# A change to a kernel

A Trainium2 kernel in raw Bass. Each change is traced through the code before it is run; then its result is given, and at the end why.

## The inputs

From the reference program:

~~~python
kernel_name = 'mk_seq_preln_d1_jaxref_r8_4b14d4'
_drawn_inputs = setup_inputs
def setup_inputs(seed: int=0):
    np.random.seed(seed)
    _w = jnp.asarray
    def _L0_attn_setup():
        import jax, jax.numpy as jnp
        import numpy as np
        HEADS = 16
        def _fm(t):
            return jax.nn.elu(t) + 1.0
        key = jax.random.key(seed)
        ks = jax.random.split(key, 9)
        B, N, D = (4, 1024, 128)
        s = 1.0 / np.sqrt(D)
        return {'x': jax.random.normal(ks[0], (B, N, D), dtype=jnp.float32), 'wq': jax.random.normal(ks[1], (D, D), dtype=jnp.float32) * s, 'bq': jnp.zeros((D,), dtype=jnp.float32), 'wk': jax.random.normal(ks[2], (D, D), dtype=jnp.float32) * s, 'bk': jnp.zeros((D,), dtype=jnp.float32), 'wv': jax.random.normal(ks[3], (D, D), dtype=jnp.float32) * s, 'bv': jnp.zeros((D,), dtype=jnp.float32), 'wo': jax.random.normal(ks[4], (D, D), dtype=jnp.float32) * s, 'bo': jnp.zeros((D,), dtype=jnp.float32)}
    _L0_attn_in = _L0_attn_setup()
    def _L0_ffn_setup():
        import jax, jax.numpy as jnp
        import numpy as np
        B, S, D, E, F = (2, 256, 128, 8, 512)
        key = jax.random.key(seed)
        ks = jax.random.split(key, 4)
        return {'hidden_states': jax.random.normal(ks[0], (B, S, D), dtype=jnp.float32), 'Wr': jax.random.normal(ks[1], (D, E), dtype=jnp.float32) * (1.0 / np.sqrt(D)), 'W1': jax.random.normal(ks[2], (E, D, F), dtype=jnp.float32) * (1.0 / np.sqrt(D)), 'b1': jnp.zeros((E, F), dtype=jnp.float32), 'W2': jax.random.normal(ks[3], (E, F, D), dtype=jnp.float32) * (1.0 / np.sqrt(F)), 'b2': jnp.zeros((E, D), dtype=jnp.float32)}
    _L0_ffn_in = _L0_ffn_setup()
    _d = {'L0_attn_x': _L0_attn_in['x'], 'L0_attn_wq': _L0_attn_in['wq'], 'L0_attn_bq': _L0_attn_in['bq'], 'L0_attn_wk': _L0_attn_in['wk'], 'L0_attn_bk': _L0_attn_in['bk'], 'L0_attn_wv': _L0_attn_in['wv'], 'L0_attn_bv': _L0_attn_in['bv'], 'L0_attn_wo': _L0_attn_in['wo'], 'L0_attn_bo': _L0_attn_in['bo'], 'L0_ffn_Wr': _L0_ffn_in['Wr'], 'L0_ffn_W1': _L0_ffn_in['W1'], 'L0_ffn_b1': _L0_ffn_in['b1'], 'L0_ffn_W2': _L0_ffn_in['W2'], 'L0_ffn_b2': _L0_ffn_in['b2']}
    _x0 = _d['L0_attn_x']
    _d['L0_attn_x'] = jax.random.normal(jax.random.fold_in(jax.random.key(seed), 1), (4, 512, 128), dtype=_x0.dtype)
    del _x0
    return _d
def setup_inputs(seed=0):
    import zlib
    import numpy as np
    out = dict(_drawn_inputs(seed))
    spreads = {'L0_attn_bq': (0.0, 2.0),
     'L0_attn_bk': (0.0, 2.0),
     'L0_attn_bv': (0.0, 0.1),
     'L0_attn_bo': (0.0, 0.1),
     'L0_ffn_b1': (0.0, 0.314),
     'L0_ffn_b2': (0.0, 0.1)}
    factors = {}
    for name, (base, spread) in spreads.items():
        noise = np.random.default_rng([zlib.crc32(name.encode()), seed]).standard_normal(out[name].shape)
        drawn = base * np.exp(spread * noise) if base else spread * noise
        out[name] = jnp.asarray(drawn.astype(out[name].dtype))
    for name, factor in factors.items():
        out[name] = (out[name] * factor).astype(out[name].dtype)
    return out
~~~

## The kernel

This version passes the check below.

~~~python
from contextlib import ExitStack
import concourse.bass as bass
from concourse import mybir
F32 = mybir.dt.float32
F16 = mybir.dt.float16
BF16 = mybir.dt.bfloat16
I32 = mybir.dt.int32
U32 = mybir.dt.uint32
ALU = mybir.AluOpType
ACT = mybir.ActivationFunctionType
AX_X = mybir.AxisListType.X
P = 128
HEADS = 16
LN_EPS = 1e-5
DEN_EPS = 1e-6
WARM_START = 14
WARM_ROUTING = 42
WARM_FIRST = 4
WARM_LAST = (3, 6, 10, 1, 3, 5)
VEC = 2
def preln_linear_attention_moe(nc, x, wq, bq, wk, bk, wv, bv, wo, bo, Wr, W1, b1, W2, b2, out):
    B, N, D = x.shape
    E, _, F = W1.shape
    assert D == P and N % P == 0 and F % P == 0
    J = N // P
    T = B * J
    TOK = B * N
    HD = D // HEADS
    FC = F // P
    SLOT_TILES = T + E - 1
    RING = 4
    W1_RING = 3
    SHIFT = 7
    PROB, NUMBER = D, D + 1
    TAIL = D + 4
    ROW = D + TAIL
    REGION = TOK + P
    NV = D + 1
    ND = D + HEADS
    CNT = J * E
    SKIP = 2 * TOK
    assert P == 1 << SHIFT
    with ExitStack() as ctx:
        def sb(name, shape, dt=F32):
            return ctx.enter_context(nc.sbuf_tensor(name, shape, dt))
        def ps(name, shape, dt=F32):
            return ctx.enter_context(nc.psum_tensor(name, shape, dt))
        def sem(name):
            return ctx.enter_context(nc.semaphore(name))
        rows_dram = nc.dram_tensor("routed_rows", [(E + 1) * REGION, ROW], F32, kind="Internal").ap()
        x_sb = sb("x_sb", [P, T, D])
        wq_sb = sb("wq_sb", [P, D])
        wkv_sb = sb("wkv_sb", [P, 2 * D])
        wo_sb = sb("wo_sb", [P, D])
        wr_sb = sb("wr_sb", [P, E])
        w1_sb = sb("w1_sb", [P, E, F])
        w2_sb = [sb(f"w2_sb{c}", [P, E, D]) for c in range(FC)]
        b1_rows = sb("b1_rows", [E * FC, P])
        b1_sb = sb("b1_sb", [P, E * FC])
        b2_sb = sb("b2_sb", [P, E * D])
        bias_in = sb("bias_in", [P, 4 * D])
        bias_b = sb("bias_b", [P, 4 * D])
        bias_hi = sb("bias_hi", [P, 4 * D], BF16)
        bias_rest = sb("bias_rest", [P, 4 * D])
        bias_mid = sb("bias_mid", [P, 4 * D], BF16)
        part_mask = sb("part_mask", [P, 1])
        part_step = sb("part_step", [P, 2])
        bias_rows = sb("bias_rows", [P, 4 * D], BF16)
        ident = sb("ident", [P, P])
        head_mask = sb("head_mask", [P, D])
        head_sel = sb("head_sel", [P, HEADS])
        before = sb("before", [P, P], F16)
        ones16 = sb("ones16", [P, P], F16)
        ones_bf = sb("ones_bf", [P, N], BF16)
        region = sb("region", [P, J, E])
        tile_row0 = sb("tile_row0", [P, SLOT_TILES])
        tile_no = sb("tile_no", [P, SLOT_TILES, E - 1])
        ones_e = sb("ones_e", [P, E])
        pad_rows = sb("pad_rows", [P, ROW])
        minus_half = sb("minus_half", [P, J])
        st1 = sb("st1", [P, T, 6])
        mv1 = sb("mv1", [P, T, 2])
        ve1 = sb("ve1", [P, T])
        nm1 = sb("nm1", [P, T])
        rs1 = sb("rs1", [P, T])
        nmr1 = sb("nmr1", [P, T])
        xn = sb("xn", [P, T, D])
        xnT = sb("xnT", [P, T, D])
        e_q = sb("e_q", [P, 2, N])
        qT = sb("qT", [P, B, N])
        e_k = sb("e_k", [P, 2 * J, D])
        k_sb = sb("k_sb", [P, T, D])
        v_sb = sb("v_sb", [P, T, NV])
        kvd = sb("kvd", [P, B, ND])
        den = sb("den", [P, T, HEADS])
        zed = sb("zed", [P, T, HEADS])
        sc = sb("sc", [P, T, D])
        scT = sb("scT", [P, T, D])
        st2 = sb("st2", [P, T, 6])
        mv2 = sb("mv2", [P, T, 2])
        ve2 = sb("ve2", [P, T])
        nm2 = sb("nm2", [P, T])
        rs2 = sb("rs2", [P, T])
        rows = sb("rows", [P, T, ROW])
        hT = sb("hT", [P, T, D])
        lmax = sb("lmax", [P, T])
        lm = sb("lm", [P, T, E])
        pick = sb("pick", [P, T, E])
        first = sb("first", [P, T])
        onehot = sb("onehot", [P, T, E], F16)
        total = sb("total", [P, B, E], F16)
        ex = sb("ex", [P, T, E])
        exsum = sb("exsum", [P, T])
        rk_m = sb("rk_m", [P, T, E])
        rank = sb("rank", [P, T])
        slot_at = sb("slot_at", [P, T], I32)
        count_up = sb("count_up", [P, E], I32)
        tiles_e = sb("tiles_e", [P, E], I32)
        tiles_incl = sb("tiles_incl", [P, E])
        past = sb("past", [P, SLOT_TILES, E - 1])
        tile_expert = sb("tile_expert", [P, SLOT_TILES + 1], I32)
        step_e = sb("step_e", [P, 2, E - 1])
        stepped = sb("stepped", [P, 2, SLOT_TILES, E - 1])
        stepped_n = sb("stepped_n", [P, 2, SLOT_TILES])
        start_own = sb("start_own", [P, SLOT_TILES])
        last_first = sb("last_first", [P, 1])
        tile_start = sb("tile_start", [P, SLOT_TILES + 1], I32)
        again = sb("again", [P, SLOT_TILES])
        skip_row = sb("skip_row", [P, SLOT_TILES], I32)
        part_no = sb("part_no", [P, 1])
        slot = sb("slot", [P, SLOT_TILES, ROW])
        tT = sb("tT", [P, RING, P])
        w1_st = sb("w1_st", [P, W1_RING, F])
        hid = sb("hid", [P, 2, FC, P])
        yb = sb("yb", [P, 2, D])
        pair23 = ps("bank23", [P, 2, 512])
        pair56 = ps("bank56", [P, 2, 512])
        bank = {i: ps(f"bank{i}", [P, 512]) for i in (0, 1, 4, 7)}
        bank |= {2: pair23[:, 0], 3: pair23[:, 1], 5: pair56[:, 0], 6: pair56[:, 1]}
        xnT_ps = bank[0]
        att_ps = bank[1]
        q_ps = bank[1]
        kv_ps = pair23[:].rearrange("p a (j c) -> p (a j) c", j=2)
        ks_ps = bank[4]
        hT_ps = bank[4]
        nd_ps = pair56[:].rearrange("p a (j c) -> p (a j) c", j=2)
        scT_ps = bank[7]
        lg_ps = bank[7][:, 0:J * E]
        rk_ps = bank[0][:, 0:J * E]
        b1_ps = bank[5]
        cnt_ps = bank[0]
        warm_ps = bank[2]
        tT_ps = [bank[0], bank[4]]
        hid_ps = [bank[2], bank[3]]
        y_ps = [bank[5], bank[6]]
        x_in = [sem(f"x_in{b}") for b in range(B)]
        wq_in, wkv_in, bias_in_s, wo_in, wr_in = sem("wq_in"), sem("wkv_in"), sem("bias_in_s"), sem("wo_in"), sem("wr_in")
        b1_in, b2_in, w1_in, w2_in = sem("b1_in"), sem("b2_in"), sem("w1_in"), sem("w2_in")
        pool_set, pool_const = sem("pool_set"), sem("pool_const")
        masks_s, xnv_s, dve_const, bias_ch, bias_done = sem("masks_s"), sem("xnv_s"), sem("dve_const"), sem("bias_ch"), sem("bias_done")
        st1_s, mv1_s, ve1_s, rs1_s, nmr1_s, xn_s = sem("st1_s"), sem("mv1_s"), sem("ve1_s"), sem("rs1_s"), sem("nmr1_s"), sem("xn_s")
        xnT_mm, xnT_s = sem("xnT_mm"), sem("xnT_s")
        q_mm, eq_s, q_s = sem("q_mm"), sem("eq_s"), sem("q_s")
        kv_mm, ek_s, k_s, v_s = sem("kv_mm"), sem("ek_s"), sem("k_s"), sem("v_s")
        ks_mm, kvd_s = sem("ks_mm"), sem("kvd_s")
        nd_mm, den_s, zed_s, sc_s = sem("nd_mm"), sem("den_s"), sem("zed_s"), sem("sc_s")
        scT_mm, scT_s = sem("scT_mm"), sem("scT_s")
        att_mm, x1_s = sem("att_mm"), sem("x1_s")
        st2_s, mv2_s, ve2_s, rs2_s, h_s = sem("st2_s"), sem("mv2_s"), sem("ve2_s"), sem("rs2_s"), sem("h_s")
        hT_mm, hT_s = sem("hT_mm"), sem("hT_s")
        lg_mm, lmax_s, lm_s, pick_s, first_s, onehot_s, total_s = (sem("lg_mm"), sem("lmax_s"), sem("lm_s"), sem("pick_s"),
                                                                  sem("first_s"), sem("onehot_s"), sem("total_s"))
        ex_s, exsum_s, prob_s = sem("ex_s"), sem("exsum_s"), sem("prob_s")
        rk_mm, rkm_s, rank_s, slot_at_s, number_s = sem("rk_mm"), sem("rkm_s"), sem("rank_s"), sem("slot_at_s"), sem("number_s")
        rows_out, pads_out = sem("rows_out"), sem("pads_out")
        cnt_mm, route_ch, tile_expert_s, tile_start_s = (sem("cnt_mm"), sem("route_ch"), sem("tile_expert_s"),
                                                         sem("tile_start_s"))
        b1_mm, b1_s = sem("b1_mm"), sem("b1_s")
        slot_in = [sem(f"slot_in{i}") for i in range(SLOT_TILES)]
        y_out = sem("y_out")
        tT_mm, tT_s, w1_s = sem("tT_mm"), sem("tT_s"), sem("w1_s")
        hid_mm, hid_s, y_mm, yb_s, y_s = sem("hid_mm"), sem("hid_s"), sem("y_mm"), sem("yb_s"), sem("y_s")
        block = ctx.enter_context(nc.Block())
        x_v = x.rearrange("b (p j) d -> b p j d", j=J)
        out_flat = out.rearrange("b n d -> (b n) d")
        def tiles(b):
            return slice(b * J, (b + 1) * J)
        def tile_values(engine, table, top):
            return nc.values_load_multi_w_load_instructions(
                table[0:1, 0:SLOT_TILES], engines=[engine], min_val=0, max_val=top,
                skip_runtime_bounds_check_because="sums of counts of tokens and tiles, which the shapes bound")[1]
        @block.sync
        def _(sp):
            sp.dma_start(x_sb[:, tiles(0), :], x_v[0]).then_inc(x_in[0], 16)
            sp.dma_start(x_sb[:, tiles(1), :], x_v[1]).then_inc(x_in[1], 16)
            for i, bias in enumerate((bq, bk, bv, bo)):
                sp.dma_start(bias_in[:, i * D:(i + 1) * D], bias.partition_broadcast(P)).then_inc(bias_in_s, 16)
            for b in range(2, B):
                sp.dma_start(x_sb[:, tiles(b), :], x_v[b]).then_inc(x_in[b], 16)
            sp.dma_start(wo_sb[:], wo).then_inc(wo_in, 16)
            sp.dma_start(wr_sb[:], Wr).then_inc(wr_in, 16)
            sp.dma_start(b1_rows[:], b1.rearrange("e (c p) -> (e c) p", p=P)).then_inc(b1_in, 16)
            for h in range(2):
                es = slice(h * E // 2, (h + 1) * E // 2)
                sp.dma_start(w1_sb[:, es, :], W1[es].rearrange("e d f -> d e f")).then_inc(w1_in, 16)
            for c in range(FC):
                sp.dma_start(w2_sb[c][:], W2[:, c * P:(c + 1) * P, :].rearrange("e p d -> p e d")).then_inc(w2_in, 16)
            sp.dma_start(b2_sb[:], b2.rearrange("e d -> (e d)").partition_broadcast(P)).then_inc(b2_in, 16)
            sp.wait_ge(number_s, 2)
            sp.dma_start(rows_dram.rearrange("(r n) c -> r n c", n=REGION)[0:E, REGION - P:, :].rearrange("r p c -> p r c"),
                         pad_rows[:].unsqueeze(1).broadcast_to([P, E, ROW])).then_inc(pads_out, 16)
            sp.wait_ge(tile_start_s, 1)
            at = tile_values(mybir.EngineType.SP, tile_start, (E + 1) * REGION - P)
            sp.wait_ge(pads_out, 16)
            sp.wait_ge(rows_out, 16 * T)
            for i in range(SLOT_TILES):
                sp.dma_start(slot[:, i, :], rows_dram[bass.ds(at[i], P), :]).then_inc(slot_in[i], 16)
            sp.wait_ge(y_out, 16 * SLOT_TILES)
        @block.gpsimd
        def _(pool):
            n = [0]
            def cleared(ins):
                n[0] += 1
                ins.then_inc(pool_set, 1)
                pool.wait_ge(pool_set, n[0])
            def select(t, pattern, cm, op, fill, base=0):
                return pool.affine_select(out=t, in_=t, compare_op=op, fill=fill, base=base, pattern=pattern,
                                          channel_multiplier=cm)
            cleared(pool.memset(ident[:], 0.0))
            select(ident[:], [[-1, P]], 1, ALU.not_equal, 1.0).then_inc(pool_const, 1)
            pool.memset(minus_half[:], -0.5).then_inc(pool_const, 1)
            cleared(pool.memset(part_mask[:], 1.0))
            select(part_mask[:], [[0, 1]], -1, ALU.is_ge, 0.0, base=2).then_inc(masks_s, 1)
            cleared(pool.memset(part_step[:], -1.0))
            select(part_step[:], [[-1, 2]], 1, ALU.is_ge, 0.0, base=-1).then_inc(masks_s, 1)
            def ln_scale(b, mv_s, mv, ve_s, ve, nm, rs_s, rs):
                pool.wait_ge(mv_s, J * (b + 1))
                pool.tensor_scalar(ve[:, tiles(b)], mv[:, tiles(b), 1], LN_EPS, None, ALU.add).then_inc(ve_s, 1)
                pool.tensor_scalar(nm[:, tiles(b)], mv[:, tiles(b), 0], -1.0, None, ALU.mult).then_inc(ve_s, 1)
                pool.wait_ge(ve_s, 2 * (b + 1))
                pool.tensor_tensor(rs[:, tiles(b)], ve[:, tiles(b)], minus_half[:], ALU.pow).then_inc(rs_s, 1)
                pool.wait_ge(rs_s, b + 1)
            def ln1(b):
                ln_scale(b, mv1_s, mv1, ve1_s, ve1, nm1, rs1_s, rs1)
                pool.tensor_tensor(nmr1[:, tiles(b)], nm1[:, tiles(b)], rs1[:, tiles(b)], ALU.mult).then_inc(nmr1_s, 1)
            def ln2(b):
                if b == B - 1:
                    pool.wait_ge(ve2_s, 2 * (b + 1))
                    pool.tensor_tensor(rs2[:, tiles(b)], ve2[:, tiles(b)], minus_half[:], ALU.pow).then_inc(rs2_s, 1)
                    return
                ln_scale(b, mv2_s, mv2, ve2_s, ve2, nm2, rs2_s, rs2)
                for t in range(b * J, (b + 1) * J):
                    pool.tensor_scalar(rows[:, t, 0:D], rows[:, t, D:2 * D], nm2[:, t:t + 1], rs2[:, t:t + 1],
                                       ALU.add, ALU.mult).then_inc(h_s, 1)
            def scatter_rows(b):
                pool.wait_ge(slot_at_s, b + 1)
                pool.wait_ge(prob_s, b + 1)
                pool.wait_ge(h_s, J * (b + 1))
                for t in range(b * J, (b + 1) * J):
                    pool.indirect_dma_start(
                        out=rows_dram, out_offset=bass.IndirectOffsetOnAxis(ap=slot_at[:, t:t + 1].bitcast(U32), axis=0),
                        in_=rows[:, t, :], in_offset=None, bounds_check=(E + 1) * REGION - 1, oob_is_err=False)\
                        .then_inc(rows_out, 16)
            def scatter_output(i):
                pool.wait_ge(y_s, i + 1)
                pool.indirect_dma_start(
                    out=out_flat,
                    out_offset=bass.IndirectOffsetOnAxis(ap=slot[:, i, D + NUMBER:D + NUMBER + 1].bitcast(U32), axis=0),
                    in_=slot[:, i, D:2 * D], in_offset=None, bounds_check=TOK - 1, oob_is_err=False)\
                    .then_inc(y_out, 16)
            ln1(0)
            cleared(pool.memset(head_mask[:], 1.0))
            hm = head_mask[:].rearrange("p (h e) -> p h e", e=HD)
            cleared(select(hm, [[-HD, HEADS], [0, HD]], 1, ALU.is_ge, 0.0))
            cleared(select(hm, [[HD, HEADS], [0, HD]], -1, ALU.is_ge, 0.0, base=HD - 1))
            cleared(pool.memset(head_sel[:], 1.0))
            cleared(select(head_sel[:], [[-HD, HEADS]], 1, ALU.is_ge, 0.0))
            select(head_sel[:], [[HD, HEADS]], -1, ALU.is_ge, 0.0, base=HD - 1).then_inc(pool_const, 1)
            ln1(1)
            cleared(pool.memset(before[:], 1.0))
            select(before[:], [[1, P]], -1, ALU.is_gt, 0.0).then_inc(pool_const, 1)
            pool.iota(region[:], pattern=[[0, J], [-1, E]], base=E, channel_multiplier=0,
                      allow_small_or_imprecise_dtypes=True).then_inc(pool_const, 1)
            ln1(2)
            ln1(3)
            pool.wait_ge(dve_const, 6)
            pool.iota(rows[:, :, D + NUMBER].bitcast(I32), pattern=[[N, B], [1, J]], base=0, channel_multiplier=J)\
                .then_inc(number_s, 1)
            pool.iota(pad_rows[:, D + NUMBER:D + NUMBER + 1].bitcast(I32), pattern=[[0, 1]], base=SKIP,
                      channel_multiplier=0).then_inc(number_s, 1)
            pool.iota(tile_row0[:], pattern=[[P, SLOT_TILES]], base=E * REGION, channel_multiplier=0,
                      allow_small_or_imprecise_dtypes=True).then_inc(pool_const, 1)
            pool.iota(part_no[:], pattern=[[0, 1]], base=0, channel_multiplier=1,
                      allow_small_or_imprecise_dtypes=True).then_inc(pool_const, 1)
            pool.iota(tile_no[:], pattern=[[1, SLOT_TILES], [0, E - 1]], base=0, channel_multiplier=0,
                      allow_small_or_imprecise_dtypes=True).then_inc(pool_const, 1)
            pool.wait_ge(number_s, 1)
            ln2(0)
            ln2(1)
            scatter_rows(0)
            ln2(2)
            scatter_rows(1)
            ln2(3)
            scatter_rows(2)
            scatter_rows(3)
            for i in range(SLOT_TILES):
                scatter_output(i)
        @block.scalar
        def _(act):
            act.dma_start(wq_sb[:], wq).then_inc(wq_in, 16)
            act.dma_start(wkv_sb[:, 0:D], wk).then_inc(wkv_in, 16)
            act.dma_start(wkv_sb[:, D:2 * D], wv).then_inc(wkv_in, 16)
            act.preload_act_table(ACT.Exp)
            def normalise(b):
                act.wait_ge(x_in[b], 16)
                act.wait_ge(nmr1_s, b + 1)
                for t in range(b * J, (b + 1) * J - (VEC if b == 0 else 0)):
                    act.activation(xn[:, t, :], x_sb[:, t, :], ACT.Identity, bias=nmr1[:, t:t + 1],
                                   scale=rs1[:, t:t + 1]).then_inc(xn_s, 1)
            def copy_xnT(b):
                act.wait_ge(xnT_mm, b + 1)
                act.copy(xnT[:, tiles(b), :], xnT_ps[:].rearrange("p (j d) -> p j d", j=J)).then_inc(xnT_s, 1)
            def exp_q(b):
                act.wait_ge(q_mm, b + 1)
                act.activation(e_q[:, b % 2, :], q_ps[:], ACT.Exp, bias=-1.0).then_inc(eq_s, 1)
            def exp_k_copy_v(b):
                for h in range(2):
                    act.wait_ge(kv_mm, 2 * b + h + 1)
                    ts = slice(b * J + 2 * h, b * J + 2 * h + 2)
                    kv = kv_ps[:, 2 * h:2 * h + 2, :]
                    es = slice(b % 2 * J + 2 * h, b % 2 * J + 2 * h + 2)
                    act.activation(e_k[:, es, :], kv[:, :, 0:D], ACT.Exp, bias=-1.0).then_inc(ek_s, 1)
                    act.copy(v_sb[:, ts, 0:D], kv[:, :, D:2 * D]).then_inc(v_s, 1)
            def copy_scT(b):
                act.wait_ge(scT_mm, b + 1)
                act.copy(scT[:, tiles(b), :], scT_ps[:].rearrange("p (j d) -> p j d", j=J)).then_inc(scT_s, 1)
            def copy_hT(b):
                act.wait_ge(hT_mm, b + 1)
                act.copy(hT[:, tiles(b), :], hT_ps[:].rearrange("p (j d) -> p j d", j=J)).then_inc(hT_s, 1)
            def exp_logits(b):
                act.wait_ge(lm_s, b + 1)
                act.activation(ex[:, tiles(b), :], lm[:, tiles(b), :], ACT.Exp).then_inc(ex_s, 1)
            normalise(0)
            for s in range(B + 2):
                if s < B:
                    copy_xnT(s)
                    if s + 1 < B:
                        normalise(s + 1)
                if 3 <= s <= B:
                    exp_logits(s - 3)
                if s < B:
                    exp_q(s)
                    exp_k_copy_v(s)
                if 1 <= s <= B:
                    copy_scT(s - 1)
                if s >= 2:
                    copy_hT(s - 2)
                if s == B:
                    exp_logits(s - 2)
            exp_logits(B - 1)
            act.wait_ge(b1_mm, 1)
            act.copy(b1_sb[:], b1_ps[:, 0:E * FC]).then_inc(b1_s, 1)
            act.preload_act_table(ACT.Gelu)
            act.wait_ge(tile_expert_s, 1)
            expert = tile_values(mybir.EngineType.Activation, tile_expert, E - 1)
            def copy_tT(i):
                act.wait_ge(tT_mm, i + 1)
                act.copy(tT[:, i % RING, :], tT_ps[i % 2][:, 0:P]).then_inc(tT_s, 1)
            def gelu(i):
                act.wait_ge(hid_mm, i + 1)
                for c in range(FC):
                    act.activation(hid[:, i % 2, c, :], hid_ps[i % 2][:, c * P:(c + 1) * P], ACT.Gelu,
                                   bias=b1_sb[:, bass.ds(expert[i] * FC + c, 1)]).then_inc(hid_s, 1)
            copy_tT(0)
            copy_tT(1)
            gelu(0)
            for i in range(SLOT_TILES):
                if i + 2 < SLOT_TILES:
                    copy_tT(i + 2)
                if i + 1 < SLOT_TILES:
                    gelu(i + 1)
        @block.vector
        def _(dve):
            dve.memset(ones_bf[:], 1.0).then_inc(dve_const, 1)
            dve.memset(ones16[:], 1.0).then_inc(dve_const, 1)
            dve.memset(ones_e[:], 1.0).then_inc(dve_const, 1)
            dve.memset(v_sb[:, :, D:NV], 1.0).then_inc(dve_const, 1)
            dve.memset(rows[:, :, 2 * D:ROW], 0.0).then_inc(dve_const, 1)
            dve.memset(pad_rows[:], 0.0).then_inc(dve_const, 1)
            def moments(t0, src, st_s, st, mv_s, mv):
                for t in range(t0, t0 + J):
                    dve.bn_stats(st[:, t, :], src[:, t, :]).then_inc(st_s, 1)
                for t in range(t0, t0 + J):
                    dve.wait_ge(st_s, t + 1)
                    dve.bn_aggr(mv[:, t, :], st[:, t, :]).then_inc(mv_s, 1)
            def moments1(b):
                dve.wait_ge(x_in[b], 16)
                moments(b * J, x_sb, st1_s, st1, mv1_s, mv1)
            def bias_parts():
                c = [0]
                def step(ins):
                    c[0] += 1
                    ins.then_inc(bias_ch, 1)
                    dve.wait_ge(bias_ch, c[0])
                dve.wait_ge(bias_in_s, 64)
                dve.wait_ge(masks_s, 2)
                dve.tensor_scalar(bias_b[:, 2 * D:], bias_in[:, 2 * D:], part_mask[:], None, ALU.mult)\
                    .then_inc(bias_ch, 1)
                c[0] += 1
                step(dve.tensor_scalar(bias_b[:, 0:2 * D], bias_in[:, 0:2 * D], 1.0, part_mask[:], ALU.add, ALU.mult))
                step(dve.tensor_copy(bias_hi[:], bias_b[:]))
                step(dve.scalar_tensor_tensor(out=bias_rest[:], in0=bias_hi[:], scalar=part_step[:, 0:1],
                                              in1=bias_b[:], op0=ALU.mult, op1=ALU.add))
                step(dve.tensor_copy(bias_mid[:], bias_rest[:]))
                dve.scalar_tensor_tensor(out=bias_rows[:], in0=bias_mid[:], scalar=part_step[:, 1:2],
                                         in1=bias_rest[:], op0=ALU.mult, op1=ALU.add).then_inc(bias_done, 1)
            def feature_q(b):
                dve.wait_ge(eq_s, b + 1)
                dve.scalar_tensor_tensor(out=qT[:, b, :], in0=e_q[:, b % 2, :], scalar=1.0, in1=q_ps[:], op0=ALU.min,
                                         op1=ALU.max).then_inc(q_s, 1)
            def feature_k(b):
                for h in range(2):
                    ts = slice(b * J + 2 * h, b * J + 2 * h + 2)
                    es = slice(b % 2 * J + 2 * h, b % 2 * J + 2 * h + 2)
                    kv = kv_ps[:, 2 * h:2 * h + 2, :]
                    dve.wait_ge(v_s, 2 * b + h + 1)
                    dve.scalar_tensor_tensor(out=k_sb[:, ts, :], in0=e_k[:, es, :], scalar=1.0, in1=kv[:, :, 0:D],
                                             op0=ALU.min, op1=ALU.max).then_inc(k_s, 1)
            def head_blocks(b):
                dve.wait_ge(ks_mm, b + 1)
                if b == 0:
                    dve.wait_ge(pool_const, 3)
                dve.tensor_tensor(kvd[:, b, 0:D], ks_ps[:, 0:D], head_mask[:], ALU.mult).then_inc(kvd_s, 1)
                dve.tensor_scalar(kvd[:, b, D:ND], head_sel[:], ks_ps[:, D:NV], None, ALU.mult).then_inc(kvd_s, 1)
            def attend(b):
                dve.wait_ge(nd_mm, b + 1)
                dve.tensor_scalar(den[:, tiles(b), :], nd_ps[:, :, D:ND], DEN_EPS, None, ALU.add).then_inc(den_s, 1)
                dve.wait_ge(den_s, b + 1)
                dve.reciprocal(zed[:, tiles(b), :], den[:, tiles(b), :]).then_inc(zed_s, 1)
                dve.wait_ge(zed_s, b + 1)
                dve.tensor_tensor(sc[:, tiles(b), :].rearrange("p j (h e) -> p j h e", e=HD),
                                  nd_ps[:, :, 0:D].rearrange("p j (h e) -> p j h e", e=HD),
                                  zed[:, tiles(b), :].unsqueeze(3).broadcast_to([P, J, HEADS, HD]), ALU.mult)\
                    .then_inc(sc_s, 1)
            def residual(b):
                dve.wait_ge(att_mm, b + 1)
                dve.tensor_tensor(rows[:, tiles(b), D:2 * D], att_ps[:].rearrange("p (j d) -> p j d", j=J),
                                  x_sb[:, tiles(b), :], ALU.add).then_inc(x1_s, 1)
                dve.wait_ge(x1_s, b + 1)
                moments(b * J, rows[:, :, D:2 * D], st2_s, st2, mv2_s, mv2)
            def last_scales(b):
                dve.wait_ge(mv2_s, J * (b + 1))
                dve.tensor_scalar(ve2[:, tiles(b)], mv2[:, tiles(b), 1], LN_EPS, None, ALU.add).then_inc(ve2_s, 1)
                dve.tensor_scalar(nm2[:, tiles(b)], mv2[:, tiles(b), 0], -1.0, None, ALU.mult).then_inc(ve2_s, 1)
            def last_rows(b):
                dve.wait_ge(ve2_s, 2 * (b + 1))
                dve.wait_ge(rs2_s, b + 1)
                for t in range(b * J, (b + 1) * J):
                    dve.tensor_scalar(rows[:, t, 0:D], rows[:, t, D:2 * D], nm2[:, t:t + 1], rs2[:, t:t + 1],
                                      ALU.add, ALU.mult).then_inc(h_s, 1)
            def route(b):
                ts = tiles(b)
                lg = lg_ps.rearrange("p (j e) -> p j e", j=J)
                dve.wait_ge(lg_mm, b + 1)
                dve.tensor_reduce(lmax[:, ts], lg, AX_X, ALU.max).then_inc(lmax_s, 1)
                dve.wait_ge(lmax_s, b + 1)
                dve.tensor_tensor(lm[:, ts, :], lg, lmax[:, ts].unsqueeze(2).broadcast_to([P, J, E]), ALU.subtract)\
                    .then_inc(lm_s, 1)
                dve.wait_ge(lm_s, b + 1)
                if b == 0:
                    dve.wait_ge(pool_const, 5)
                dve.scalar_tensor_tensor(out=pick[:, ts, :], in0=lm[:, ts, :], scalar=0.0, in1=region[:],
                                         op0=ALU.is_equal, op1=ALU.mult).then_inc(pick_s, 1)
                dve.wait_ge(pick_s, b + 1)
                dve.tensor_reduce(first[:, ts], pick[:, ts, :], AX_X, ALU.max).then_inc(first_s, 1)
                dve.wait_ge(first_s, b + 1)
                dve.tensor_tensor(onehot[:, ts, :], region[:], first[:, ts].unsqueeze(2).broadcast_to([P, J, E]),
                                  ALU.is_equal).then_inc(onehot_s, 1)
                dve.wait_ge(onehot_s, b + 1)
                with nc.allow_low_precision(reason="counts up to the tiles of a batch"):
                    dve.tensor_reduce(total[:, b, :], onehot[:, ts, :].rearrange("p j e -> p e j"), AX_X, ALU.add)\
                        .then_inc(total_s, 1)
            def top_probability(b):
                dve.wait_ge(ex_s, b + 1)
                dve.tensor_reduce(exsum[:, tiles(b)], ex[:, tiles(b), :], AX_X, ALU.add).then_inc(exsum_s, 1)
                dve.wait_ge(exsum_s, b + 1)
                dve.reciprocal(rows[:, tiles(b), 2 * D], exsum[:, tiles(b)]).then_inc(prob_s, 1)
            def slots(b):
                ts = tiles(b)
                if b < B - 1:
                    dve.wait_ge(rk_mm, b + 1)
                dve.tensor_tensor(rk_m[:, ts, :], rk_ps.rearrange("p (j e) -> p j e", j=J),
                                  onehot[:, ts, :], ALU.mult).then_inc(rkm_s, 1)
                dve.wait_ge(rkm_s, b + 1)
                dve.tensor_reduce(rank[:, ts], rk_m[:, ts, :], AX_X, ALU.add).then_inc(rank_s, 1)
                dve.wait_ge(rank_s, b + 1)
                dve.scalar_tensor_tensor(out=slot_at[:, ts], in0=first[:, ts], scalar=float(REGION), in1=rank[:, ts],
                                         op0=ALU.mult, op1=ALU.add).then_inc(slot_at_s, 1)
            moments1(0)
            moments1(1)
            dve.wait_ge(nmr1_s, 1)
            for t in range(J - VEC, J):
                dve.tensor_scalar(xn[:, t, :], x_sb[:, t, :], rs1[:, t:t + 1], nmr1[:, t:t + 1], ALU.mult, ALU.add)\
                    .then_inc(xnv_s, 1)
            bias_parts()
            for b in range(2, B):
                moments1(b)
            for s in range(B + 2):
                if 1 <= s <= B:
                    head_blocks(s - 1)
                if 3 <= s <= B:
                    route(s - 3)
                if s < B:
                    feature_q(s)
                if 1 <= s <= B:
                    attend(s - 1)
                if s < B:
                    feature_k(s)
                if 3 <= s <= B:
                    top_probability(s - 3)
                    slots(s - 3)
                if 1 <= s <= B:
                    residual(s - 1)
                if s == B:
                    last_scales(B - 1)
                if s >= B:
                    route(s - 2)
                if s == B:
                    last_rows(B - 1)
                    top_probability(B - 2)
                    slots(B - 2)
            top_probability(B - 1)
            c = [0]
            def step(ins):
                c[0] += 1
                ins.then_inc(route_ch, 1)
                dve.wait_ge(route_ch, c[0])
            dve.wait_ge(pool_const, 8)
            dve.wait_ge(cnt_mm, 1)
            cnt = cnt_ps[:, CNT:CNT + E]
            slots(B - 1)
            step(dve.tensor_scalar(count_up[:], cnt, float(P - 1), None, ALU.add))
            step(dve.tensor_scalar(tiles_e[:], count_up[:], SHIFT, None, ALU.logical_shift_right))
            dve.scalar_tensor_tensor(out=step_e[:, 1, :], in0=cnt[:, 1:E], scalar=float(P - 1 - REGION),
                                     in1=count_up[:, 0:E - 1], op0=ALU.add, op1=ALU.subtract).then_inc(route_ch, 1)
            c[0] += 1
            step(dve.tensor_tensor_scan(tiles_incl[:], ones_e[:], tiles_e[:], 0.0, ALU.mult, ALU.add))
            step(dve.tensor_tensor(past[:], tile_no[:],
                                   tiles_incl[:, 0:E - 1].unsqueeze(1).broadcast_to([P, SLOT_TILES, E - 1]), ALU.is_ge))
            with nc.allow_low_precision(reason="whole numbers up to the number of experts"):
                dve.tensor_reduce(tile_expert[:, 0:SLOT_TILES], past[:], AX_X, ALU.add).then_inc(tile_expert_s, 1)
            dve.tensor_scalar(last_first[:], count_up[:, 0:1], float(E * REGION - P - (P - 1)), None, ALU.add)\
                .then_inc(route_ch, 1)
            c[0] += 1
            step(dve.tensor_scalar(step_e[:, 0, :], tiles_e[:, 0:E - 1], float(-P), float(-REGION), ALU.mult, ALU.add))
            step(dve.tensor_tensor(stepped[:], past[:].unsqueeze(1).broadcast_to([P, 2, SLOT_TILES, E - 1]),
                                   step_e[:].unsqueeze(2).broadcast_to([P, 2, SLOT_TILES, E - 1]), ALU.mult))
            step(dve.tensor_reduce(stepped_n[:], stepped[:], AX_X, ALU.add))
            step(dve.tensor_tensor(start_own[:], stepped_n[:, 0, :], tile_row0[:], ALU.add))
            dve.scalar_tensor_tensor(out=tile_start[:, 0:SLOT_TILES], in0=stepped_n[:, 1, :], scalar=last_first[:],
                                     in1=start_own[:], op0=ALU.add, op1=ALU.min).then_inc(tile_start_s, 1)
            step(dve.scalar_tensor_tensor(out=again[:], in0=stepped_n[:, 1, :], scalar=last_first[:], in1=start_own[:],
                                          op0=ALU.add, op1=ALU.subtract))
            step(dve.tensor_scalar(again[:], again[:], part_no[:], 0.0, ALU.add, ALU.is_lt))
            dve.tensor_scalar(skip_row[:], again[:], float(SKIP), None, ALU.mult).then_inc(route_ch, 1)
            dve.wait_ge(tile_expert_s, 1)
            expert = tile_values(mybir.EngineType.DVE, tile_expert, E - 1)
            def stage_w1(i):
                if i >= W1_RING:
                    dve.wait_ge(hid_mm, i - W1_RING + 1)
                dve.tensor_copy(w1_st[:, i % W1_RING, :],
                                w1_sb[:].rearrange("p e f -> p (e f)")[:, bass.ds(expert[i] * F, F)]).then_inc(w1_s, 1)
            def output_rows(i):
                dve.wait_ge(y_mm, i + 1)
                dve.tensor_tensor(yb[:, i % 2, :], y_ps[i % 2][:, 0:D], b2_sb[:, bass.ds(expert[i] * D, D)], ALU.add)\
                    .then_inc(yb_s, 1)
                at = slot[:, i, D + NUMBER:D + NUMBER + 1].bitcast(I32)
                dve.tensor_tensor(at, at, skip_row[:, i:i + 1], ALU.max)
                dve.wait_ge(yb_s, i + 1)
                dve.scalar_tensor_tensor(out=slot[:, i, D:2 * D], in0=yb[:, i % 2, :],
                                         scalar=slot[:, i, D + PROB:D + PROB + 1], in1=slot[:, i, D:2 * D],
                                         op0=ALU.mult, op1=ALU.add).then_inc(y_s, 1)
            dve.wait_ge(w1_in, 32)
            for i in range(W1_RING):
                stage_w1(i)
            dve.wait_ge(b2_in, 16)
            for i in range(SLOT_TILES):
                if i + W1_RING < SLOT_TILES:
                    stage_w1(i + W1_RING)
                dve.wait_ge(slot_in[i], 16)
                output_rows(i)
        @block.tensor
        def _(pe):
            def normalised_T(b):
                if b == 0:
                    pe.wait_ge(pool_const, 1)
                else:
                    pe.wait_ge(xnT_s, b)
                for j in range(J):
                    if b:
                        pe.wait_ge(xn_s, b * J + j + 1 - VEC)
                    elif j < J - VEC:
                        pe.wait_ge(xn_s, j + 1)
                    else:
                        pe.wait_ge(xnv_s, j + 1 - (J - VEC))
                    last = pe.transpose(xnT_ps[:, j * P:(j + 1) * P], xn[:, b * J + j, :], ident[:])
                last.then_inc(xnT_mm, 1)
            def product_ks(b):
                pe.wait_ge(k_s, 2 * (b + 1))
                pe.wait_ge(v_s, 2 * (b + 1))
                if b == 0:
                    pe.wait_ge(dve_const, 6)
                if b >= 2:
                    pe.wait_ge(hT_s, b - 1)
                for j in range(J):
                    t = b * J + j
                    last = pe.matmul(ks_ps[:, 0:NV], k_sb[:, t, :], v_sb[:, t, :], start=j == 0, stop=j == J - 1)
                last.then_inc(ks_mm, 1)
            def product_q(b):
                pe.wait_ge(xnT_s, b + 1)
                if b == 0:
                    pe.wait_ge(wq_in, 16)
                elif b >= 2:
                    pe.wait_ge(x1_s, b - 1)
                else:
                    pe.wait_ge(q_s, b)
                pe.matmul(q_ps[:], wq_sb[:], xnT[:, tiles(b), :].rearrange("p j d -> p (j d)"), start=True, stop=False)
                if b == 0:
                    pe.wait_ge(bias_done, 1)
                pe.matmul(q_ps[:], bias_rows[:, 0:D], ones_bf[:], start=False, stop=True).then_inc(q_mm, 1)
            def product_kv(b):
                if b == 0:
                    pe.wait_ge(wkv_in, 32)
                else:
                    pe.wait_ge(k_s, 2 * b)
                    pe.wait_ge(v_s, 2 * b)
                for j in range(J):
                    dst = kv_ps[:, j, :]
                    pe.matmul(dst, xnT[:, b * J + j, :], wkv_sb[:], start=True, stop=False)
                    last = pe.matmul(dst, ones_bf[:, 0:P], bias_rows[:, D:3 * D], start=False, stop=True)
                    if j % 2:
                        last.then_inc(kv_mm, 1)
            def product_nd(b):
                pe.wait_ge(q_s, b + 1)
                pe.wait_ge(kvd_s, 2 * (b + 1))
                if b >= 1:
                    pe.wait_ge(sc_s, b)
                for j in range(J):
                    last = pe.matmul(nd_ps[:, j, 0:ND], qT[:, b, j * P:(j + 1) * P],
                                     kvd[:, b, :], start=True, stop=True)
                last.then_inc(nd_mm, 1)
            def scores_T(b):
                pe.wait_ge(sc_s, b + 1)
                if b >= 2:
                    pe.wait_ge(lm_s, b - 1)
                for j in range(J):
                    last = pe.transpose(scT_ps[:, j * P:(j + 1) * P], sc[:, b * J + j, :], ident[:])
                last.then_inc(scT_mm, 1)
            def rows_T(b):
                pe.wait_ge(kvd_s, 2 * min(b + 2, B))
                for j in range(J):
                    pe.wait_ge(h_s, b * J + j + 1)
                    last = pe.transpose(hT_ps[:, j * P:(j + 1) * P], rows[:, b * J + j, 0:D], ident[:])
                last.then_inc(hT_mm, 1)
            def product_o(b):
                pe.wait_ge(scT_s, b + 1)
                pe.wait_ge(q_s, min(b + 2, B))
                if b == 0:
                    pe.wait_ge(wo_in, 16)
                for j in range(J):
                    dst = att_ps[:, j * D:(j + 1) * D]
                    pe.matmul(dst, scT[:, b * J + j, :], wo_sb[:], start=True, stop=False)
                    last = pe.matmul(dst, ones_bf[:, 0:P], bias_rows[:, 3 * D:4 * D], start=False, stop=True)
                last.then_inc(att_mm, 1)
            def logits(b):
                pe.wait_ge(hT_s, b + 1)
                pe.wait_ge(scT_s, min(b + 2, B))
                if b == B - 1:
                    pe.wait_ge(lm_s, b)
                if b == 0:
                    pe.wait_ge(wr_in, 16)
                for j in range(J):
                    last = pe.matmul(lg_ps[:, j * E:(j + 1) * E], hT[:, b * J + j, :], wr_sb[:], start=True, stop=True)
                last.then_inc(lg_mm, 1)
            def rank_sums(b):
                if b == 0:
                    pe.wait_ge(pool_const, 4)
                pe.wait_ge(onehot_s, b + 1)
                pe.wait_ge(xnT_s, B)
                if b >= 1:
                    pe.wait_ge(rkm_s, b)
                pe.wait_ge(total_s, b + 1)
                t0 = b * J
                rk = rk_ps
                pe.matmul(rk, before[:], onehot[:, tiles(b), :].rearrange("p j e -> p (j e)"), start=True, stop=False)
                for a in range(b):
                    pe.matmul(rk.rearrange("p (j e) -> p j e", e=E), ones16[:],
                              total[:, a:a + 1, :].broadcast_to([P, J, E]), start=False, stop=False)
                for j in range(J - 1):
                    last = pe.matmul(rk[:, (j + 1) * E:].rearrange("p (j e) -> p j e", e=E), ones16[:],
                                     onehot[:, t0 + j:t0 + j + 1, :].broadcast_to([P, J - 1 - j, E]), start=False,
                                     stop=j == J - 2)
                if b < B - 1:
                    last.then_inc(rk_mm, 1)
                    return
                for a in range(B):
                    last = pe.matmul(cnt_ps[:, CNT:CNT + E], ones16[:], total[:, a, :], start=a == 0, stop=a == B - 1)
                last.then_inc(cnt_mm, 1)
            def keep_warm(n):
                for _ in range(n):
                    pe.matmul(warm_ps[:], ones_bf[:, 0:P], ones_bf[:], start=True, stop=True)
            pe.wait_ge(dve_const, 1)
            keep_warm(WARM_START)
            for s in range(B + 2):
                if s < B:
                    normalised_T(s)
                if s == 0:
                    keep_warm(WARM_FIRST)
                if 1 <= s <= B:
                    product_ks(s - 1)
                if s < B:
                    product_q(s)
                if s == B:
                    keep_warm(WARM_LAST[0])
                if 1 <= s <= B:
                    product_nd(s - 1)
                if s < B:
                    product_kv(s)
                if 3 <= s <= B:
                    rank_sums(s - 3)
                if s == B:
                    keep_warm(WARM_LAST[1])
                if 1 <= s <= B:
                    scores_T(s - 1)
                if s >= 2:
                    rows_T(s - 2)
                if 1 <= s <= B:
                    product_o(s - 1)
                if s == B + 1:
                    keep_warm(WARM_LAST[4])
                if s >= 2:
                    logits(s - 2)
                if s == B:
                    keep_warm(WARM_LAST[2])
                    rank_sums(B - 2)
                    keep_warm(WARM_LAST[3])
            pe.wait_ge(b1_in, 16)
            pe.wait_ge(sc_s, B)
            pe.transpose(b1_ps[:, 0:E * FC], b1_rows[:], ident[0:E * FC, 0:E * FC]).then_inc(b1_mm, 1)
            keep_warm(WARM_LAST[5])
            rank_sums(B - 1)
            keep_warm(WARM_ROUTING)
            pe.wait_ge(tile_expert_s, 1)
            expert = tile_values(mybir.EngineType.PE, tile_expert, E - 1)
            def slots_T(i):
                if i >= 2:
                    pe.wait_ge(tT_s, i - 1)
                pe.wait_ge(slot_in[i], 16)
                pe.transpose(tT_ps[i % 2][:, 0:P], slot[:, i, 0:D], ident[:]).then_inc(tT_mm, 1)
            def hidden(i):
                pe.wait_ge(tT_s, i + 1)
                pe.wait_ge(w1_s, i + 1)
                if i >= 2:
                    pe.wait_ge(hid_s, (i - 1) * FC)
                for c in range(FC):
                    last = pe.matmul(hid_ps[i % 2][:, c * P:(c + 1) * P], w1_st[:, i % W1_RING, c * P:(c + 1) * P],
                                     tT[:, i % RING, :], start=True, stop=True)
                last.then_inc(hid_mm, 1)
            def down(i):
                if i == 0:
                    pe.wait_ge(w2_in, 16 * FC)
                pe.wait_ge(hid_s, (i + 1) * FC)
                if i >= 2:
                    pe.wait_ge(yb_s, i - 1)
                for c in range(FC):
                    last = pe.matmul(y_ps[i % 2][:, 0:D], hid[:, i % 2, c, :],
                                     w2_sb[c][:].rearrange("p e d -> p (e d)")[:, bass.ds(expert[i] * D, D)],
                                     start=c == 0, stop=c == FC - 1)
                last.then_inc(y_mm, 1)
            pe.wait_ge(b1_s, 1)
            slots_T(0)
            slots_T(1)
            hidden(0)
            for i in range(SLOT_TILES):
                if i + 2 < SLOT_TILES:
                    slots_T(i + 2)
                if i + 1 < SLOT_TILES:
                    hidden(i + 1)
                down(i)
_INS = ['L0_attn_x', 'L0_attn_wq', 'L0_attn_bq', 'L0_attn_wk', 'L0_attn_bk', 'L0_attn_wv', 'L0_attn_bv', 'L0_attn_wo',
        'L0_attn_bo', 'L0_ffn_Wr', 'L0_ffn_W1', 'L0_ffn_b1', 'L0_ffn_W2', 'L0_ffn_b2']
def kernel(**inputs):
    import numpy as _np
    import concourse.bacc as _bacc
    from concourse import mybir as _mybir
    from concourse.bass_utils import run_bass_kernel_spmd as _run
    nc = _bacc.Bacc("TRN2", target_bir_lowering=False, num_devices=1)
    arrays, args = {}, []
    for name in _INS:
        a = _np.ascontiguousarray(inputs[name])
        arrays[f"in_{name}_dram"] = a
        args.append(nc.dram_tensor(f"in_{name}_dram", a.shape, _mybir.dt.from_np(a.dtype), kind="ExternalInput").ap())
    shape = inputs['L0_attn_x'].shape
    args.append(nc.dram_tensor("out_0_dram", shape, _mybir.dt.float32, kind="ExternalOutput").ap())
    preln_linear_attention_moe(nc, *args)
    r = _run(nc, [arrays], core_ids=[0])
    return r.results[0]["out_0_dram"]
~~~

## The check

Each version is built for the chip and then run in the instruction-level simulator with its race detector on. The run must end, and the outputs must be finite and agree with the reference within bounds. A version can fail by a data race, a semaphore race, a deadlock, NaN or inf, wrong values, a read of memory that it has not written, or a refusal by the build. The simulator fills memory that was never written with NaN and refuses most reads of bytes that still belong to an earlier tile.

## Change 1, to the kernel above

~~~diff
--- before.py
+++ after.py
@@ -29,7 +29,7 @@
     FC = F // P
     SLOT_TILES = T + E - 1
     RING = 4
-    W1_RING = 3
+    W1_RING = 6
     SHIFT = 7
     PROB, NUMBER = D, D + 1
     TAIL = D + 4
@@ -53,7 +53,6 @@
         wkv_sb = sb("wkv_sb", [P, 2 * D])
         wo_sb = sb("wo_sb", [P, D])
         wr_sb = sb("wr_sb", [P, E])
-        w1_sb = sb("w1_sb", [P, E, F])
         w2_sb = [sb(f"w2_sb{c}", [P, E, D]) for c in range(FC)]
         b1_rows = sb("b1_rows", [E * FC, P])
         b1_sb = sb("b1_sb", [P, E * FC])
@@ -155,7 +154,8 @@
         y_ps = [bank[5], bank[6]]
         x_in = [sem(f"x_in{b}") for b in range(B)]
         wq_in, wkv_in, bias_in_s, wo_in, wr_in = sem("wq_in"), sem("wkv_in"), sem("bias_in_s"), sem("wo_in"), sem("wr_in")
-        b1_in, b2_in, w1_in, w2_in = sem("b1_in"), sem("b2_in"), sem("w1_in"), sem("w2_in")
+        b1_in, b2_in, w2_in = sem("b1_in"), sem("b2_in"), sem("w2_in")
+        w1_in = [sem(f"w1_in{k}") for k in range(W1_RING)]
         pool_set, pool_const = sem("pool_set"), sem("pool_const")
         masks_s, xnv_s, dve_const, bias_ch, bias_done = sem("masks_s"), sem("xnv_s"), sem("dve_const"), sem("bias_ch"), sem("bias_done")
         st1_s, mv1_s, ve1_s, rs1_s, nmr1_s, xn_s = sem("st1_s"), sem("mv1_s"), sem("ve1_s"), sem("rs1_s"), sem("nmr1_s"), sem("xn_s")
@@ -178,7 +178,7 @@
         b1_mm, b1_s = sem("b1_mm"), sem("b1_s")
         slot_in = [sem(f"slot_in{i}") for i in range(SLOT_TILES)]
         y_out = sem("y_out")
-        tT_mm, tT_s, w1_s = sem("tT_mm"), sem("tT_s"), sem("w1_s")
+        tT_mm, tT_s = sem("tT_mm"), sem("tT_s")
         hid_mm, hid_s, y_mm, yb_s, y_s = sem("hid_mm"), sem("hid_s"), sem("y_mm"), sem("yb_s"), sem("y_s")
         block = ctx.enter_context(nc.Block())
         x_v = x.rearrange("b (p j) d -> b p j d", j=J)
@@ -200,21 +200,30 @@
             sp.dma_start(wo_sb[:], wo).then_inc(wo_in, 16)
             sp.dma_start(wr_sb[:], Wr).then_inc(wr_in, 16)
             sp.dma_start(b1_rows[:], b1.rearrange("e (c p) -> (e c) p", p=P)).then_inc(b1_in, 16)
-            for h in range(2):
-                es = slice(h * E // 2, (h + 1) * E // 2)
-                sp.dma_start(w1_sb[:, es, :], W1[es].rearrange("e d f -> d e f")).then_inc(w1_in, 16)
             for c in range(FC):
                 sp.dma_start(w2_sb[c][:], W2[:, c * P:(c + 1) * P, :].rearrange("e p d -> p e d")).then_inc(w2_in, 16)
             sp.dma_start(b2_sb[:], b2.rearrange("e d -> (e d)").partition_broadcast(P)).then_inc(b2_in, 16)
             sp.wait_ge(number_s, 2)
             sp.dma_start(rows_dram.rearrange("(r n) c -> r n c", n=REGION)[0:E, REGION - P:, :].rearrange("r p c -> p r c"),
                          pad_rows[:].unsqueeze(1).broadcast_to([P, E, ROW])).then_inc(pads_out, 16)
+            w1_rows = W1.rearrange("e d f -> (e d) f")
+            def stage_w1(i):
+                if i >= W1_RING:
+                    sp.wait_ge(hid_mm, i - W1_RING + 1)
+                sp.dma_start(w1_st[:, i % W1_RING, :], w1_rows[bass.ds(expert[i] * D, D), :])\
+                    .then_inc(w1_in[i % W1_RING], 16)
+            sp.wait_ge(tile_expert_s, 1)
+            expert = tile_values(mybir.EngineType.SP, tile_expert, E - 1)
+            stage_w1(0)
+            stage_w1(1)
             sp.wait_ge(tile_start_s, 1)
             at = tile_values(mybir.EngineType.SP, tile_start, (E + 1) * REGION - P)
             sp.wait_ge(pads_out, 16)
             sp.wait_ge(rows_out, 16 * T)
             for i in range(SLOT_TILES):
                 sp.dma_start(slot[:, i, :], rows_dram[bass.ds(at[i], P), :]).then_inc(slot_in[i], 16)
+                if i + 2 < SLOT_TILES:
+                    stage_w1(i + 2)
             sp.wait_ge(y_out, 16 * SLOT_TILES)
         @block.gpsimd
         def _(pool):
@@ -562,14 +571,9 @@
             step(dve.scalar_tensor_tensor(out=again[:], in0=stepped_n[:, 1, :], scalar=last_first[:], in1=start_own[:],
                                           op0=ALU.add, op1=ALU.subtract))
             step(dve.tensor_scalar(again[:], again[:], part_no[:], 0.0, ALU.add, ALU.is_lt))
-            dve.tensor_scalar(skip_row[:], again[:], float(SKIP), None, ALU.mult).then_inc(route_ch, 1)
+            step(dve.tensor_scalar(skip_row[:], again[:], float(SKIP), None, ALU.mult))
             dve.wait_ge(tile_expert_s, 1)
             expert = tile_values(mybir.EngineType.DVE, tile_expert, E - 1)
-            def stage_w1(i):
-                if i >= W1_RING:
-                    dve.wait_ge(hid_mm, i - W1_RING + 1)
-                dve.tensor_copy(w1_st[:, i % W1_RING, :],
-                                w1_sb[:].rearrange("p e f -> p (e f)")[:, bass.ds(expert[i] * F, F)]).then_inc(w1_s, 1)
             def output_rows(i):
                 dve.wait_ge(y_mm, i + 1)
                 dve.tensor_tensor(yb[:, i % 2, :], y_ps[i % 2][:, 0:D], b2_sb[:, bass.ds(expert[i] * D, D)], ALU.add)\
@@ -580,13 +584,8 @@
                 dve.scalar_tensor_tensor(out=slot[:, i, D:2 * D], in0=yb[:, i % 2, :],
                                          scalar=slot[:, i, D + PROB:D + PROB + 1], in1=slot[:, i, D:2 * D],
                                          op0=ALU.mult, op1=ALU.add).then_inc(y_s, 1)
-            dve.wait_ge(w1_in, 32)
-            for i in range(W1_RING):
-                stage_w1(i)
             dve.wait_ge(b2_in, 16)
             for i in range(SLOT_TILES):
-                if i + W1_RING < SLOT_TILES:
-                    stage_w1(i + W1_RING)
                 dve.wait_ge(slot_in[i], 16)
                 output_rows(i)
         @block.tensor
@@ -759,7 +758,7 @@
                 pe.transpose(tT_ps[i % 2][:, 0:P], slot[:, i, 0:D], ident[:]).then_inc(tT_mm, 1)
             def hidden(i):
                 pe.wait_ge(tT_s, i + 1)
-                pe.wait_ge(w1_s, i + 1)
+                pe.wait_ge(w1_in[i % W1_RING], 16 * (i // W1_RING + 1))
                 if i >= 2:
                     pe.wait_ge(hid_s, (i - 1) * FC)
                 for c in range(FC):
~~~

### Trace

1. The hunks in order, with B=4, N=512, D=128, E=8, F=512, J=4, T=16, FC=4, SLOT_TILES=23, REGION=2176:
 - `W1_RING` goes from 3 to 6, so `w1_st` is [128, 6, 512].
 - The resident `w1_sb` goes.
 - `w1_in` becomes six semaphores, one per ring slot.
 - `w1_s` goes.
 - On `sp`: the two bulk W1 loads go. `w1_rows`, `stage_w1`, a wait on `tile_expert_s`, a register load `expert`, stages 0 and 1, and stage i+2 after each slot load are added.
 - On `dve`: the `skip_row` write becomes a `step`; `stage_w1`, its calls and the wait on `w1_in` go.
 - On `pe`: `hidden` waits on `w1_in[i % W1_RING]`.

2. Space and semaphores. Per partition `w1_sb` took 8·512·4 = 16384 bytes and the old ring 3·2048 = 6144; the new ring takes 12288, so SBUF use falls by 10240. Semaphores rise by four: six replace one, and `w1_s` goes. The printed list comes to about 111, against the 256 per NeuronCore that the Trainium skill gives. Both close.

3. Operands of the new DMA. `W1.rearrange("e d f -> (e d) f")` has 1024 rows. The offset is `expert[i] * D`, at most 7·128 = 896, and 896+128 = 1024, so it stays inside. The source block is [128, 512] and row d of expert e is row e·128+d, which is what the old `"e d f -> d e f"` placed at partition d. The destination `w1_st[:, k, :]` is [128, 512] fp32 with partitions in dim 0. There is no cast and no transpose, so issue from SP is a plain copy. `expert` is assigned before `stage_w1(0)` runs, so the closure resolves.

4. Register load on SP. Are the bytes written first? `tensor_reduce(tile_expert[:, 0:SLOT_TILES], ...)` carries `.then_inc(tile_expert_s, 1)`, and `sp.wait_ge(tile_expert_s, 1)` precedes `tile_values`. The load reads columns 0:23, all written. SP then holds 23 experts and 23 starts: after stages 0 and 1, 21 experts remain with 23 starts, 44 live values and some temporaries. The size of the register file is not on the page and the Trainium skill does not say. This leaves a small unknown at the build.

5. First trips of the ring. `stage_w1(0)` and `(1)` meet no `hid_mm` wait and increment `w1_in[0]` and `w1_in[1]` to 16. Loop trip 0 issues slot 0 and stage 2; trip 3 issues slot 3 and stage 5. `hidden(0)` waits `w1_in[0] >= 16`; `hidden(5)` waits `w1_in[5] >= 16`. Each slot's writer is thus complete before its first read.

6. Reuse. Can stage 6 overwrite slot 0 under a reader? It waits `hid_mm >= 6-6+1 = 1`, raised by the last matmul of `hidden(0)`; matmuls complete in program order by the Trainium skill's TensorE page, so all four reads of slot 0 have ended. `hidden(6)` then waits `w1_in[0] >= 32`. Middle: stage 12 waits `hid_mm >= 7`, `hidden(12)` waits 48. Last: stage 22, slot 4, waits `hid_mm >= 17`, and `hidden(22)` waits `w1_in[4] >= 16·(22//6+1) = 64`; slot 4 had stages 4, 10, 16, 22, which is four increments of 16. The counts agree.

7. Semaphore sharing. The Trainium skill's DMA page warns that two DMAs in flight on one semaphore can satisfy a wait early. Stage i is issued only after `hidden(i-6)` has finished, and that matmul had waited for the full count of stage i-6. Thus only one DMA per semaphore is in flight, and the increment is ordered after the earlier wait.

8. Cycle over SP. Trip i issues slot i, then stage i+2, which waits `hid_mm >= i-3`, that is `hidden(i-4)`. That needs slot i-4 and stage i-4, issued on trips i-4 and i-6, plus `hid_s` of i-6. At i=4 the wait is for 1: `hidden(0)` needs only slot 0 and stage 0, but PE first issues `slots_T(0)` and `slots_T(1)`, needing slots 0 and 1, both issued. At i=20 the wait is for 17: on PE `hidden(16)` follows `slots_T(17)` and `down(14)`, which need slot 17 and `yb_s` up to 13; DVE reaches those with slots up to 13. No wait points at a DMA SP has yet to issue. The early wait on `tile_expert_s` sits after the pad DMA, whose `number_s` comes from Pool, and DVE's routing needs nothing from SP's later work.

9. Orders that left with `w1_s`. Formerly PE's wait on `w1_s` implied that earlier DVE work had ended. What relied on it? `skip_row` is read by `dve.tensor_tensor(at, at, skip_row[:, i:i + 1], ALU.max)`; the Trainium skill says program order does not make a same-engine read after write safe on VectorE. Now `step(dve.tensor_scalar(skip_row[:], ...))` waits on its own `route_ch` value, and `c[0]` was bumped for every earlier `route_ch` increment, so the count matches. This replaces the lost order.

10. PSUM handovers formerly covered by it. Bank 0: DVE reads `cnt` and `rk_ps` there; `slots_T(0)` waits `slot_in[0]`, issued after `tile_start_s`, which follows those reads. Banks 2 and 3: DVE's last `feature_k` read raises `k_s` to 8, awaited in `product_ks(3)`. Bank 4: the last `hT` copy raises `hT_s`, awaited by `logits(3)`. Banks 5 and 6: `sc_s` and `b1_s` are awaited, and reuse waits on `yb_s`. All are held by other waits.

11. The DVE tail without staging. `output_rows(i)` still waits `slot_in[i]`, `y_mm` and `yb_s`. `at` is written before the final operation that raises `y_s`, with the `yb_s` wait between, and Pool waits `y_s`. `hid` reuse: `gelu(i)` waits `hid_mm`, whose matmul follows `down(i-2)` on PE. `tT` slot i%4 is rewritten after `slots_T(i)`, which follows `hidden(i-4)`. No removed DVE wait was the sole guard.

12. Weighing. No race, cycle or miscount follows from the steps; the register count on SP is the residue. The riskiest new access is the DMA into a reused `w1_st` slot, closed by `sp.wait_ge(hid_mm, i - W1_RING + 1)` with its per-slot semaphore. The forecast is that the version passes.

Verdict before the run: it passes the check (chance of passing: 84 in 100).

### Result

The version passed the check. It also gave the right result on a Trainium2 chip.

## Why change 1 passed

A near version failed with a data race:

~~~text
RaceCondition: Single-core race (core 0)
READ(skip_row) without proper synchronization with prior op WRITE(skip_row) which is DVE instruction #179, but this READ is only synchronized with DVE instructions through #178.
Prior Instruction I-1885 : DVE TensorScalarPtr wait:S[route_ch]>=12 out=[dt.int32@skip_row_set:[[23, 128], [1, 23]]] in=[dt.float32@again_set:[[23, 128], [1, 23]], 4096] op0=AluOpType.mult reverse0=False op1=AluOpType.bypass reverse1=False apply_transpose=False is_tensor_scalar_addr=False is_scalar_tensor_tensor=False is_tensor_tensor_scan=False negate_second_output=False  update:S[route_ch]++1
[cut]
~~~

From that version to this one:

~~~diff
--- before.py
+++ after.py
@@ -572,5 +572,5 @@
                                           op0=ALU.add, op1=ALU.subtract))
             step(dve.tensor_scalar(again[:], again[:], part_no[:], 0.0, ALU.add, ALU.is_lt))
-            dve.tensor_scalar(skip_row[:], again[:], float(SKIP), None, ALU.mult).then_inc(route_ch, 1)
+            step(dve.tensor_scalar(skip_row[:], again[:], float(SKIP), None, ALU.mult))
             dve.wait_ge(tile_expert_s, 1)
             expert = tile_values(mybir.EngineType.DVE, tile_expert, E - 1)
~~~

The easiest place to break was not the new ring but the removal of DVE's staging. In the earlier kernel, `skip_row` was written with a bare `.then_inc(route_ch, 1)`. Later DVE copies raised `w1_s`, `hidden` on PE waited for it, and DVE's `dve.wait_ge(y_mm, i + 1)` closed the loop. That chain ordered the write before `dve.tensor_tensor(at, at, skip_row[:, i:i + 1], ALU.max)`.

With W1 loaded by SP, the chain is gone. `step(dve.tensor_scalar(skip_row[:], ...))` replaces it: it is the thirteenth `route_ch` increment and DVE waits for 13.

The near version differs only there. Its message reports a READ of `skip_row` synchronized only through DVE #178, while the write is #179, whose own `wait:S[route_ch]>=12` covers the ops before it. The reader is likely that `tensor_tensor`. The rule is the Trainium skill's: program order does not make a same-engine read after write safe on VectorE.

The ring holds by `sp.wait_ge(hid_mm, i - W1_RING + 1)` and one semaphore per ring slot: stage 22 brings `w1_in[4]` to 64, the value `hidden(22)` awaits.

The trace in hindsight. The forecast was right. Step 9 decided it: it found the order lost with `w1_s` and the `step` that replaces it, which the near version's message confirms. Steps 6 and 7 soundly close the ring.

Step 8 has a miscount: "DVE reaches those with slots up to 13". `down(14)` waits `yb_s` for 13, which `output_rows(12)` raises, so slots 0 to 12 suffice; the absence of a cycle stands.

Step 4's doubt, the register count for 44 live values on SP, rested on a size not printed. The build accepted the kernel, which settles that doubt for this version.

To carry over. When work is moved off an engine, list which unrelated writes on that engine were ordered only through the removed semaphore, and check that each later read there, a same-engine VectorE read included, is still covered by a wait or an explicit drain.
